# Decoder block with selective scan, cross-attention and six windowed-attention layers

A Trainium2 kernel in Tile, and a series of changes to it. Each change is traced through the code, then its result is given.

The first stage interleaves Python generators that run a selective scan and a cross-attention for four batch pairs and leave one tile `x3[p]` per pair in SBUF. The second stage walks 96 windows `(d, b, tb)`: `project` forms normalised queries and keys, `turn` transposes them, `score` and `values` prepare the softmax weights and the values, and `attend` adds its result into `x3`. After the four windows of a pair, `feed_forward` for that pair is stepped beside the next windows. TensorE does matmuls and transposes into PSUM, ScalarE and VectorE evacuate them, GpSimd does elementwise work on SBUF. The order in which the generators are stepped fixes the code order, and the framework derives the waits from the tile accesses and gives a slot back after a tile's last access.

## The inputs

The reference program's inputs, by name, type and shape:

~~~text
x: float32 [8, 256, 128]
ctx_1024: float32 [8, 256, 128]
L0_attn_ln_g: float32 [128]
L0_attn_ln_b: float32 [128]
L0_attn_W_up1: float32 [256, 128]
L0_attn_conv_w: float32 [256, 1, 4]
L0_attn_conv_b: float32 [256]
L0_attn_W_ll: float32 [288, 256]
L0_attn_b_ll: float32 [288]
L0_attn_A_log: float32 [256, 16]
L0_attn_W_up2: float32 [256, 128]
L0_attn_W_down: float32 [128, 256]
L0_attn_b_down: float32 [128]
L0_xattn_ln_l_w: float32 [128]
L0_xattn_ln_l_b: float32 [128]
L0_xattn_ln_c_w: float32 [128]
L0_xattn_ln_c_b: float32 [128]
L0_xattn_Wq: float32 [128, 1024]
L0_xattn_Wkv: float32 [128, 2048]
L0_xattn_Wo: float32 [1024, 128]
L0_xattn_bo: float32 [128]
L0_ffn_Wqkv: float32 [6, 128, 3072]
L0_ffn_q_scale: float32 [6, 64]
L0_ffn_k_scale: float32 [6, 64]
L0_ffn_Wo: float32 [6, 1024, 128]
L0_ffn_ln_g: float32 [6, 128]
L0_ffn_ln_b: float32 [6, 128]
L0_ffn_W1: float32 [6, 128, 682]
L0_ffn_b1: float32 [6, 682]
L0_ffn_W2: float32 [6, 341, 128]
L0_ffn_b2: float32 [6, 128]
~~~

## The kernel

This version passes the check below.

~~~python
from contextlib import ExitStack
import numpy as np
import concourse.bass as bass
import concourse.tile as tile
from concourse import mybir
from concourse._compat import with_exitstack
FP = mybir.dt.float32
FR = mybir.dt.float32r
AF = mybir.ActivationFunctionType
ALU = mybir.AluOpType
AX = mybir.AxisListType
P = 128
B, S, D = 8, 256, 128
NPAIR = B // 2
TP = 2 * S
EPS = 1e-5
DI, NS, KC = 256, 16, 4
H, HD = 16, 64
INNER = H * HD
NHB = INNER // P
CLIP = 11.0
LAG = 26
EXP_CLIP = float(np.exp(-CLIP)), float(np.exp(CLIP))
DEPTH = 6
W = 32
NW = S // W
QK_SCALE = 8.0
DFF = int(D * 4 * 2 / 3)
FB = [(0, 128), (128, 128), (256, DFF - 256)]
NEG = -1.0e30
LN_EXP = "natural_log_exp_and_others"
GELU, SILU = "gelu_and_others", "silu_and_others"
_COLS = [
    ("ssm_g", 1), ("ssm_b", 1), ("ssm_bd", 1), ("lat_w", 1), ("lat_b", 1), ("ctx_w", 1),
    ("ctx_b", 1), ("bo", 1), ("conv_w", 2 * KC), ("conv_b", 2), ("b_dt", 2), ("b_bc", 1),
    ("a_log", 2 * NS), ("ff_g", DEPTH), ("ff_b", DEPTH), ("ff_b2", DEPTH), ("ff_b1", DEPTH * 6),
]
_OFF, NCOL = {}, 0
for _n, _w in _COLS:
    _OFF[_n] = NCOL
    NCOL += _w
@with_exitstack
def decoder_kernel(ctx: ExitStack, tc: tile.TileContext, a: dict, out: bass.AP):
    nc = tc.nc
    V, A, G, T = nc.vector, nc.scalar, nc.gpsimd, nc.tensor
    keep = ctx.enter_context(tc.tile_pool(name="keep", bufs=1))
    xp = ctx.enter_context(tc.tile_pool(name="xp", bufs=1))
    drp = ctx.enter_context(tc.tile_pool(name="drp", bufs=1, space=bass.MemoryType.DRAM))
    def ps_big(name):
        return psb.tile([P, 1024], FP, tag="big", name=name)
    def ps_s(name):
        return ps.tile([P, 512], FP, tag="s", name=name)
    ident = keep.tile([P, P], FP, name="ident")
    nc.sync.dma_start(out=ident, in_=a["c_ident"])
    cols = keep.tile([P, NCOL], FP, name="cols")
    nc.sync.dma_start(out=cols, in_=a["cols"])
    mean_w = keep.tile([P, P], FP, name="mean_w")
    G.memset(mean_w, 1.0 / D)
    table = {"set": None, "load": None, "users": []}
    def behind(i, j):
        tc.add_manual_dep(
            i.ins, j.ins.name,
            mybir.DependencyInfo(mybir.DependencyClass.NoSync, mybir.DependencyReason.DATA),
            reason="table",
        )
    def act(o, i, func, sets, **kw):
        if table["set"] not in sets:
            load = A.preload_act_table_set(sets[0])
            for u in table["users"]:
                behind(load, u)
            table.update(set=sets[0], load=load, users=[load])
        ins = A.activation(o, i, func, **kw)
        behind(ins, table["load"])
        table["users"].append(ins)
    def ln(o, i, **kw):
        act(o, i, AF.Ln, [LN_EXP], **kw)
    def exp(o, i, **kw):
        act(o, i, AF.Exp, [LN_EXP], **kw)
    def col(name, i=0, n=P):
        o = _OFF[name] + i
        return cols[:n, o : o + 1]
    def rstd(var):
        v = keep.tile([P, 4], FP, name="ln_v", bufs=2)
        V.tensor_scalar(v, var, EPS, None, ALU.add)
        y = keep.tile([P, 4], FP, name="ln_rs", bufs=2)
        ln(y, v)
        exp(y, y, scale=-0.5)
        V.tensor_tensor(v, v, y, ALU.mult)
        V.scalar_tensor_tensor(v, v, -0.5, y, ALU.mult, ALU.mult)
        V.scalar_tensor_tensor(y, v, 1.5, y, ALU.add, ALU.mult)
        return y
    def layernorm_steps(x, dst, g=None, b=None):
        mu = ps_s("ln_mu")
        T.matmul(mu, lhsT=mean_w, rhs=x, start=True, stop=True)
        xc = lnp.tile([P, TP], FP, name="ln_xc")
        V.tensor_tensor(xc, x, mu, ALU.subtract)
        sq = lnp.tile([P, TP], FP, name="ln_sq", bufs=1)
        A.activation(sq, xc, AF.Square)
        yield
        var = ps_s("ln_var")
        for j in range(4):
            T.matmul(
                var[:, j : j + 1], lhsT=sq[:, j * P : (j + 1) * P], rhs=mean_w[:, 0:1],
                start=True, stop=True,
            )
        rs = rstd(var[:, 0:4])
        yield
        bc = ps_s("ln_bc")
        for j in range(4):
            T.matmul(
                bc[:, j * P : (j + 1) * P], lhsT=rs[:, j : j + 1].to_broadcast([P, P]), rhs=ident,
                start=True, stop=True,
            )
        if g is None:
            V.tensor_tensor(dst, xc, bc, ALU.mult)
        else:
            V.scalar_tensor_tensor(dst, xc, g, bc, ALU.mult, ALU.mult)
            if b is not None:
                V.tensor_scalar(dst, dst, b, None, ALU.add)
    def tokens_norm(t, dst):
        st = lnp.tile([P, 4, 6], FP, name="bn_st")
        mv = lnp.tile([P, 4, 2], FP, name="bn_mv")
        for j in range(4):
            V.bn_stats(st[:, j, :], t[:, j, :])
            V.bn_aggr(mv[:, j, :], st[:, j, :])
        rs = rstd(mv[:, :, 1])
        for j in range(4):
            V.tensor_scalar(
                dst[:, j, :], t[:, j, :], mv[:, j, 0:1], rs[:, j : j + 1], ALU.subtract, ALU.mult
            )
    def turned(t, name):
        tp = ps_s(name)
        for j in range(4):
            T.transpose(tp[:, j * P : (j + 1) * P], t[:, j, :], ident)
        return tp
    def load_tokens(src, p):
        t_in = lnp.tile([P, 4, D], FP, name="t_in")
        nc.sync.dma_start(
            out=t_in, in_=src[2 * p : 2 * p + 2].rearrange("b (c q) d -> q (b c) d", q=P)
        )
        return t_in
    def split(hi, lo, raw, b=0.0):
        A.activation(hi, raw, AF.Identity, bias=b)
        if isinstance(b, float):
            V.tensor_tensor(lo, raw, hi.bitcast(FP), ALU.subtract)
        else:
            V.scalar_tensor_tensor(lo, raw, b, hi.bitcast(FP), ALU.add, ALU.subtract)
    def matmul3(o, lhsT, rhs, start=True, stop=True):
        (lh, ll), (rh, rl) = lhsT, rhs
        T.matmul(o, lhsT=lh, rhs=rh, start=start, stop=False)
        T.matmul(o, lhsT=lh, rhs=rl, start=False, stop=False)
        T.matmul(o, lhsT=ll, rhs=rh, start=False, stop=stop)
    def run(*gens):
        for g in gens:
            for _ in g:
                pass
    x2_d = [drp.tile([P, TP], FP, name=f"x2_d{p}") for p in range(NPAIR)]
    def new_x(p):
        return xp.tile([P, TP], FP, tag=f"x{p}", name=f"x{p}")
    x1 = [None] * NPAIR
    x2 = [None] * NPAIR
    early = ctx.enter_context(ExitStack())
    lnp = early.enter_context(tc.tile_pool(name="lnp", bufs=2))
    wp = early.enter_context(tc.tile_pool(name="s1w", bufs=1))
    sp = early.enter_context(tc.tile_pool(name="s1", bufs=2))
    ps = early.enter_context(tc.tile_pool(name="s1q", bufs=4, space=bass.MemoryType.PSUM))
    pe = early.enter_context(tc.tile_pool(name="s1p", bufs=1, space=bass.MemoryType.PSUM))
    w_up1 = wp.tile([P, DI], FP, name="w_up1")
    nc.sync.dma_start(out=w_up1, in_=a["w_up1T"])
    w_ll = wp.tile([P, 2, DI + 2 * NS], FP, name="w_ll")
    nc.sync.dma_start(out=w_ll, in_=a["w_llT"].rearrange("(k p) e -> p k e", p=P))
    w_up2 = wp.tile([P, DI], FP, name="w_up2")
    nc.sync.dma_start(out=w_up2, in_=a["w_up2T"])
    w_dn = wp.tile([P, 2, D], FP, name="w_dn")
    nc.sync.dma_start(out=w_dn, in_=a["w_downT"].rearrange("(k p) e -> p k e", p=P))
    aa = wp.tile([P, 2 * NS], FP, name="aa")
    exp(aa, cols[:, _OFF["a_log"] : _OFF["a_log"] + 2 * NS])
    V.tensor_scalar(aa, aa, -1.0, None, ALU.mult)
    ia = wp.tile([P, 2 * NS], FP, name="ia")
    V.reciprocal(ia, aa)
    pre_out = {}
    def pre(p):
        t_in = load_tokens(a["x"], p)
        x = sp.tile([P, TP], FP, name="x0")
        A.copy(x, turned(t_in, "t_ps"))
        tokens_norm(t_in, t_in)
        yield
        xn = sp.tile([P, TP], FP, name="xn", bufs=1)
        A.activation(
            xn, turned(t_in, "tn_ps"), AF.Identity, scale=col("ssm_g"), bias=col("ssm_b")
        )
        yield
        xm = sp.tile([P, 2, TP], FP, name="xm")
        gate = sp.tile([P, 2, TP], FP, name="gate")
        dt = sp.tile([P, 2, TP], FP, name="dt")
        accs = []
        for h in range(2):
            up_ps = ps_s("up_ps")
            T.matmul(up_ps, lhsT=w_up1[:, h * P : (h + 1) * P], rhs=xn, start=True, stop=True)
            up = sp.tile([P, 2, S + KC - 1], FP, name="up", bufs=1)
            G.memset(up[:, :, 0 : KC - 1], 0.0)
            A.copy(up[:, :, KC - 1 :], up_ps.rearrange("p (b s) -> p b s", b=2))
            acc = sp.tile([P, 2, S], FP, name="conv")
            V.tensor_scalar(acc, up[:, :, 0:S], col("conv_w", h * KC), None, ALU.mult)
            for k in range(1, KC):
                V.scalar_tensor_tensor(
                    acc, up[:, :, k : k + S], col("conv_w", h * KC + k), acc, ALU.mult, ALU.add
                )
            accs.append(acc)
            yield
        yield
        yield
        for h in range(2):
            g_ps = ps_s("g_ps")
            T.matmul(g_ps, lhsT=w_up2[:, h * P : (h + 1) * P], rhs=xn, start=True, stop=True)
            act(gate[:, h, :], g_ps, AF.Silu, [SILU])
            act(
                xm[:, h, :], accs[h].rearrange("p b s -> p (b s)"), AF.Silu, [SILU],
                bias=col("conv_b", h),
            )
        yield
        bc_ps = ps_s("bc_ps")
        for k in range(2):
            T.matmul(
                bc_ps[: 2 * NS], lhsT=w_ll[:, k, DI:], rhs=xm[:, k, :],
                start=(k == 0), stop=(k == 1),
            )
        bc = sp.tile([2 * NS, TP], FP, tag="z", name="bc", bufs=1)
        A.activation(bc, bc_ps[: 2 * NS], AF.Identity, bias=col("b_bc", 0, 2 * NS))
        bc_d = drp.tile([2, NS, TP], FP, name=f"bc_d{p}")
        nc.sync.dma_start(out=bc_d.rearrange("i n t -> (i n) t"), in_=bc)
        yield
        for h in range(2):
            d_ps = ps_s("d_ps")
            for k in range(2):
                T.matmul(
                    d_ps, lhsT=w_ll[:, k, h * P : (h + 1) * P], rhs=xm[:, k, :],
                    start=(k == 0), stop=(k == 1),
                )
            z = sp.tile([P, TP], FP, tag="z", name="z", bufs=1)
            A.activation(z, d_ps, AF.Identity, bias=col("b_dt", h))
            e = sp.tile([P, TP], FP, name="ez", bufs=1)
            A.activation(e, z, AF.Abs)
            exp(e, e, scale=-1.0)
            ln(e, e, bias=1.0)
            V.scalar_tensor_tensor(dt[:, h, :], z, 0.0, e, ALU.max, ALU.add)
            yield
        pre_out[p] = x, xm, gate, dt, bc_d
    def scan(p):
        x, xm, gate, dt, bc_d = pre_out.pop(p)
        y = sp.tile([P, 2, TP], FP, name="y", bufs=1)
        for n in range(NS):
            bcast = sp.tile([P, 2, TP], FP, name="bcast", bufs=3)
            nc.sync.dma_start(
                out=bcast, in_=bc_d[:, n, :].unsqueeze(0).to_broadcast([P, 2, TP])
            )
            ab = sp.tile([P, 2, TP], FP, name="ab")
            u = sp.tile([P, 2, TP], FP, name="u")
            for h in range(2):
                c = h * NS + n
                exp(ab[:, h, :], dt[:, h, :], scale=aa[:, c : c + 1])
                V.scalar_tensor_tensor(
                    u[:, h, :], xm[:, h, :], ia[:, c : c + 1], bcast[:, 0, :], ALU.mult, ALU.mult
                )
            V.scalar_tensor_tensor(u, ab, -1.0, u, ALU.add, ALU.mult)
            V.memset(ab.rearrange("p h (b s) -> p (h b) s", b=2)[:, :, 0:1], 0.0)
            hs = sp.tile([P, 2, TP], FP, name="hs", bufs=2)
            V.tensor_tensor_scan(
                hs.rearrange("p h t -> p (h t)"), ab.rearrange("p h t -> p (h t)"),
                u.rearrange("p h t -> p (h t)"), 0.0, ALU.mult, ALU.add,
            )
            cs = bcast[:, 1, :].unsqueeze(1).to_broadcast([P, 2, TP])
            G.tensor_tensor(hs if n else y, hs, cs, ALU.mult)
            if n:
                G.tensor_tensor(y, y, hs, ALU.add)
            yield
        yg = gate
        V.tensor_tensor(yg, y, gate, ALU.mult)
        d_ps = ps_s("dn_ps")
        for h in range(2):
            T.matmul(d_ps, lhsT=w_dn[:, h, :], rhs=yg[:, h, :], start=(h == 0), stop=(h == 1))
        r = sp.tile([P, TP], FP, tag="r", name="r", bufs=1)
        A.activation(r, d_ps, AF.Identity, bias=col("ssm_bd"))
        V.scalar_tensor_tensor(r, x, 2.0, r, ALU.mult, ALU.add)
        t = sp.tile([P, TP], FP, name="x1", bufs=2)
        yield from layernorm_steps(r, t)
        x1[p] = t
    def split_weight(src, name, n):
        hi = wp.tile([P, n], FR, name=name + "h")
        lo = wp.tile([P, n], FR, name=name + "l")
        for c in range(0, n, 512):
            raw = sp.tile([P, 512], FP, tag="w2", name="raw", bufs=3)
            nc.sync.dma_start(out=raw, in_=src[:, c : c + 512])
            split(hi[:, c : c + 512], lo[:, c : c + 512], raw)
        return hi, lo
    def part(w, c, n):
        return w[0][:, c : c + n], w[1][:, c : c + n]
    wx = {}
    def cross_weights():
        wx["kv"] = split_weight(a["L0_xattn_Wkv"], "wkv", 2 * INNER)
        yield
        wx["q"] = split_weight(a["L0_xattn_Wq"], "wq", INNER)
        wo = wp.tile([P, NHB, D], FP, name="wo2")
        nc.sync.dma_start(out=wo, in_=a["L0_xattn_Wo"].rearrange("(k p) e -> p k e", p=P))
        wx["o"] = wo
    cross = {}
    def context(p):
        t_in = load_tokens(a["ctx_1024"], p)
        tokens_norm(t_in, t_in)
        yield
        cf = sp.tile([P, TP], FP, tag="cf", name="cf", bufs=1)
        A.activation(cf, turned(t_in, "tn_ps"), AF.Identity, scale=col("ctx_w"), bias=col("ctx_b"))
        cn = [sp.tile([P, TP], FR, name=f"cn{i}") for i in range(2)]
        split(*cn, cf)
        yield
        v = sp.tile([P, 4, H, HD + 1], FP, name="v2")
        G.memset(v[:, :, :, HD : HD + 1], 1.0)
        for j in range(4):
            for i in range(2):
                pr = ps_s("pv_ps")
                matmul3(pr, part(cn, j * P, P), part(wx["kv"], INNER + i * 512, 512))
                A.copy(
                    v[:, j, i * 8 : (i + 1) * 8, 0:HD], pr.rearrange("p (h d) -> p h d", h=8)
                )
            yield
        cross[p] = cn, v
    def weights(p, hb, b):
        la = cross[p, "la"]
        if b == 0:
            qk = []
            for nm, w, src in (("q", wx["q"], la), ("k", wx["kv"], cross[p][0])):
                pr = ps_s("qk2_ps")
                matmul3(pr, part(w, hb * P, P), src)
                t = sp.tile([P, TP], FP, name=nm + "T2")
                A.activation(t, pr, AF.Copy, scale=HD**-0.5 if nm == "q" else 1.0)
                qk.append(t)
            cross[p, "qk"] = qk
        q, k = cross[p, "qk"]
        got = []
        for e in range(2):
            r = slice(e * HD, (e + 1) * HD)
            s_ps = pe.tile([P, 2, S], FP, name="s2_ps", bufs=2)
            for kb in range(2):
                k0 = b * S + kb * P
                T.matmul(
                    s_ps[:, kb, :], lhsT=k[r, k0 : k0 + P], rhs=q[r, b * S : (b + 1) * S],
                    start=True, stop=True,
                )
            w = sp.tile([P, 2, S], FP, tag="w2", name="w2", bufs=3)
            exp(w, s_ps)
            V.tensor_scalar(w, w, EXP_CLIP[1], EXP_CLIP[0], ALU.min, ALU.max)
            got.append(w)
        return got
    def attend2(p, hb, b, ws):
        v = cross[p][1]
        if b == 0:
            cross[p, "oT"] = sp.tile([P, TP], FP, name="oT2", bufs=1)
        oT = cross[p, "oT"]
        o_ps = pe.tile([P, 512], FP, name="o2_ps")
        o4 = o_ps[:, : 4 * (HD + 1)].rearrange("p (q e d) -> p q e d", q=2, e=2)
        for qb in range(2):
            for e in range(2):
                for kb in range(2):
                    T.matmul(
                        o4[:, qb, e, :], lhsT=ws[e][:, kb, qb * P : (qb + 1) * P],
                        rhs=v[:, b * 2 + kb, 2 * hb + e, :], start=(kb == 0), stop=(kb == 1),
                    )
        den = sp.tile([P, 2, 2, 1], FP, name="den2", bufs=2)
        V.reciprocal(den, o4[:, :, :, HD : HD + 1])
        on = sp.tile([P, 2, 2, HD], FP, name="on2")
        V.tensor_tensor(on, o4[:, :, :, 0:HD], den.to_broadcast([P, 2, 2, HD]), ALU.mult)
        return on, oT
    def out2(p, hb, b, on, oT):
        t_ps = ps_s("t2_ps")
        for qb in range(2):
            T.transpose(
                t_ps[:, qb * P : (qb + 1) * P], on[:, qb].rearrange("p e d -> p (e d)"), ident
            )
        A.copy(oT[:, b * S : (b + 1) * S], t_ps[:, :S])
        if b == 1:
            if hb == 0:
                cross[p, "y"] = pe.tile([P, TP], FP, name="y2_ps")
            T.matmul(
                cross[p, "y"], lhsT=wx["o"][:, hb, :], rhs=oT, start=(hb == 0), stop=(hb == NHB - 1)
            )
    def latents(p):
        lf = sp.tile([P, TP], FP, tag="cf", name="lf", bufs=1)
        yield from layernorm_steps(x1[p], lf, col("lat_w"))
        la = [sp.tile([P, TP], FR, name=f"la{i}", bufs=1) for i in range(2)]
        split(*la, lf, col("lat_b"))
        cross[p, "la"] = la
    def cross_attention(p):
        todo = [(p, hb, b) for hb in range(NHB) for b in range(2)]
        ws, late = weights(*todo[0]), None
        yield
        for i, t in enumerate(todo):
            cur, ws = ws, (weights(*todo[i + 1]) if i + 1 < len(todo) else None)
            o = attend2(*t, cur)
            if late:
                out2(*late)
            late = (*t, *o)
            yield
        out2(*late)
    def after_cross(p):
        r = sp.tile([P, TP], FP, name="r2", bufs=1)
        V.scalar_tensor_tensor(r, cross[p, "y"], col("bo"), x1[p], ALU.add, ALU.add)
        t = new_x(p)
        yield from layernorm_steps(r, t)
        nc.sync.dma_start(out=x2_d[p], in_=t)
        x2[p] = t
    def chain(*gens):
        for g in gens:
            yield from g() if callable(g) else g
    def crosses():
        for p in range(NPAIR):
            while (p, "la") not in cross:
                yield
            side = chain(after_cross(p - 1) if p else iter(()), context(p + 1) if p + 1 < NPAIR else iter(()))
            for n, _ in enumerate(cross_attention(p)):
                yield
                next(side, None)
            run(side)
        run(after_cross(NPAIR - 1))
    def ssms():
        for p in range(NPAIR):
            nxt = pre(p + 1) if p + 1 < NPAIR else iter(())
            for n, _ in enumerate(scan(p)):
                yield
                if n >= 3:
                    next(nxt, None)
            run(nxt)
            ready.append(p)
    run(pre(0))
    side = chain(cross_weights(), context(0))
    ready = []
    ssm, crs, lat = ssms(), crosses(), iter(())
    live, n = True, 0
    while live or ready or n < 200:
        live = next(ssm, live) is not live
        if next(lat, lat) is lat and ready:
            lat = latents(ready.pop(0))
            next(lat)
        if n >= 4 and next(side, side) is side and n >= LAG:
            next(crs, None)
        n += 1
    run(side, lat, crs)
    early.close()
    with ExitStack() as st:
        cp = st.enter_context(tc.tile_pool(name="s3c", bufs=1))
        wp = st.enter_context(tc.tile_pool(name="s3w", bufs=1))
        sp = st.enter_context(tc.tile_pool(name="s3", bufs=2))
        fp = st.enter_context(tc.tile_pool(name="s3f", bufs=1))
        ps = st.enter_context(tc.tile_pool(name="s3p", bufs=2, space=bass.MemoryType.PSUM))
        psb = st.enter_context(tc.tile_pool(name="s3b", bufs=3, space=bass.MemoryType.PSUM))
        rot = cp.tile([P, 4, 2, HD], FP, name="rot")
        nc.sync.dma_start(out=rot, in_=a["c_rot"])
        mask = cp.tile([P, 2, 2 * W], FP, name="mask")
        nc.sync.dma_start(out=mask, in_=a["c_mask"])
        zero = cp.tile([W, NHB * (HD + 1)], FP, name="zero")
        G.memset(zero, 0.0)
        vts = [cp.tile([P, 2, NHB, HD + 1], FP, name=f"vt{i}") for i in range(3)]
        for t in vts:
            G.memset(t[:, :, :, HD : HD + 1], 1.0)
        x3 = x2
        wts = {}
        def load_steps(d):
            sc = wp.tile([P, 4, HD], FP, name="sc")
            for i, src in enumerate((a["L0_ffn_q_scale"], a["L0_ffn_k_scale"])):
                row = src[d : d + 1, :]
                nc.sync.dma_start(out=sc[:, 2 * i, :], in_=row.to_broadcast([P, HD]))
                for u in range(2):
                    nc.sync.dma_start(
                        out=sc[:, 2 * i + 1, u * 32 : (u + 1) * 32],
                        in_=row[:, (1 - u) * 32 : (2 - u) * 32].to_broadcast([P, 32]),
                    )
            tab = wp.tile([P, 4, 2, HD], FP, name="tab", bufs=2)
            V.tensor_tensor(tab, rot, sc.unsqueeze(2).to_broadcast([P, 4, 2, HD]), ALU.mult)
            qkv = []
            for c in range(6):
                raw = wp.tile([P, 512], FP, name="raw", bufs=3)
                nc.sync.dma_start(out=raw, in_=a["L0_ffn_Wqkv"][d][:, c * 512 : (c + 1) * 512])
                hi = wp.tile([P, 512], FR, name=f"wh{c}")
                lo = wp.tile([P, 512], FR, name=f"wl{c}")
                split(hi, lo, raw)
                qkv.append((hi, lo))
            w1 = wp.tile([P, 2 * DFF], FP, name="w1")
            nc.sync.dma_start(out=w1, in_=a["L0_ffn_W1"][d])
            w1h = wp.tile([P, 2 * DFF], FR, name="w1h")
            w1l = wp.tile([P, 2 * DFF], FR, name="w1l")
            wo = wp.tile([P, NHB, D], FP, name="wo3")
            nc.sync.dma_start(out=wo, in_=a["L0_ffn_Wo"][d].rearrange("(k p) e -> p k e", p=P))
            w2 = wp.tile([P, 3, D], FP, name="w2")
            nc.sync.dma_start(
                out=w2[:, 0:2, :], in_=a["L0_ffn_W2"][d][0:256].rearrange("(k p) e -> p k e", p=P)
            )
            nc.sync.dma_start(out=w2[: DFF - 256, 2, :], in_=a["L0_ffn_W2"][d][256:DFF])
            split(w1h, w1l, w1)
            wts[d] = (qkv, tab, wo, (w1h, w1l), w2)
        def shifted(x, hi, lo):
            x4 = x.rearrange("p (b s) -> p b s", b=2)
            h4 = hi.rearrange("p (b s) -> p b s", b=2)
            l4 = lo.rearrange("p (b s) -> p b s", b=2)
            G.memset(h4[HD:, :, 0:1].bitcast(FP), 0.0)
            G.memset(l4[HD:, :, 0:1].bitcast(FP), 0.0)
            for r, o in ((slice(0, HD), 0), (slice(HD, P), 1)):
                src = x4[r, :, : S - o]
                A.copy(h4[r, :, o:], src)
                V.tensor_tensor(l4[r, :, o:], src, h4[r, :, o:].bitcast(FP), ALU.subtract)
        state = {}
        def project_part(d, b, tb, c, name):
            hi, lo = state["xs", d, b // 2]
            t0 = (b % 2) * S + tb * P
            xh, xl = hi[:, t0 : t0 + P], lo[:, t0 : t0 + P]
            pr = ps_big(name)
            for i in range(2):
                o = pr[:, i * 512 : (i + 1) * 512]
                wh, wl = wts[d][0][2 * c + i]
                T.matmul(o, lhsT=xh, rhs=wh, start=True, stop=False)
                T.matmul(o, lhsT=xh, rhs=wl, start=False, stop=False)
                T.matmul(o, lhsT=xl, rhs=wh, start=False, stop=True)
            return pr
        def project(d, b, tb):
            if b == 0 and tb == 0:
                load_steps(d)
            if b % 2 == 0 and tb == 0:
                hi = sp.tile([P, TP], FR, name="xs_hi")
                lo = sp.tile([P, TP], FR, name="xs_lo")
                shifted(x3[b // 2], hi, lo)
                state["xs", d, b // 2] = hi, lo
            tab = wts[d][1]
            yield
            yield
            ss = sp.tile([P, 2, H], FP, name="ss")
            ms, sqs = [], []
            for c in range(2):
                pr = project_part(d, b, tb, c, "qk_ps")
                sq = sp.tile([P, H, HD], FP, name="sq", bufs=2)
                A.activation(sq.rearrange("p h d -> p (h d)"), pr, AF.Square)
                m = sp.tile([P, H, HD], FP, name="qk", bufs=4)
                cs = tab[:, 2 * c, tb, :].unsqueeze(1).to_broadcast([P, H, HD])
                V.tensor_tensor(m, pr.rearrange("p (h d) -> p h d", h=H), cs, ALU.mult)
                n = sp.tile([P, H, 2, 32], FP, name="qk_sw", bufs=2)
                sn = tab[:, 2 * c + 1, tb, :].rearrange("p (u d) -> p u d", u=2)
                V.tensor_tensor(
                    n, pr.rearrange("p (h u d) -> p h u d", h=H, u=2)[:, :, ::-1, :],
                    sn.unsqueeze(1).to_broadcast([P, H, 2, 32]), ALU.mult,
                )
                sqs.append(sq)
                G.tensor_tensor(m, m, n.rearrange("p h u d -> p h (u d)"), ALU.add)
                ms.append(m)
                yield
            for c in range(2):
                V.tensor_reduce(ss[:, c, :], sqs[c], AX.X, ALU.add)
            y = sp.tile([P, 2, H], FP, name="rn")
            t = sp.tile([P, 2, H], FP, name="rt")
            V.tensor_scalar(ss, ss, 1e-24, None, ALU.max)
            ln(y, ss)
            exp(y, y, scale=-0.5)
            V.tensor_tensor(t, ss, y, ALU.mult)
            V.scalar_tensor_tensor(t, t, -0.5, y, ALU.mult, ALU.mult)
            V.scalar_tensor_tensor(y, t, 1.5, y, ALU.add, ALU.mult)
            for c in range(2):
                n = y[:, c, :].unsqueeze(2).to_broadcast([P, H, HD])
                G.tensor_tensor(ms[c], ms[c], n, ALU.mult)
            state[d, b, tb] = {"qk": ms}
            yield
        def values(d, b, tb):
            pr = project_part(d, b, tb, 2, "v_ps")
            vt = vts[state.setdefault("nv", 0) % 3]
            state["nv"] += 1
            A.copy(
                vt[:, :, :, 0:HD].rearrange("p e g d -> p g e d"),
                pr.rearrange("p (g e d) -> p g e d", g=NHB, e=2),
            )
            vv = sp.tile([P, 4, NHB * (HD + 1)], FP, name="vv")
            v2 = vt.rearrange("p e g d -> p e (g d)")
            prev = state["v"][P - W :] if tb else None
            for e in range(2):
                r = e * HD
                nc.sync.dma_start(
                    out=vv[r : r + W, 0, :], in_=prev[:, e, :] if tb else zero
                )
                nc.sync.dma_start(out=vv[r + W : r + HD, 0, :], in_=v2[0:W, e, :])
                for w in range(1, 4):
                    nc.sync.dma_start(
                        out=vv[r : r + HD, w, :], in_=v2[(w - 1) * W : (w + 1) * W, e, :]
                    )
            state["v"] = v2
            state[d, b, tb]["vv"] = vv
        def turn(d, b, tb):
            got = state[d, b, tb]
            qT = sp.tile([P, NHB, P], FP, name="qT3")
            kT = sp.tile([P, NHB, W + P], FP, name="kT3")
            if tb:
                G.tensor_copy(kT[:, :, 0:W], state["kT"][:, :, P : P + W])
            else:
                G.memset(kT[:, :, 0:W], 0.0)
            state["kT"] = kT
            for dst, t in ((kT[:, :, W:], got["qk"][1]), (qT, got["qk"][0])):
                t_ps = ps_big("qkT_ps")
                for hb in range(NHB):
                    T.transpose(
                        t_ps[:, hb * P : (hb + 1) * P],
                        t[:, 2 * hb : 2 * hb + 2, :].rearrange("p h d -> p (h d)"), ident,
                    )
                A.copy(dst, t_ps.rearrange("p (k t) -> p k t", k=NHB))
                yield
            got["qT"], got["kT"] = qT, kT
        def score(d, b, tb):
            got = state[d, b, tb]
            qT, kT = got["qT"], got["kT"]
            s_ps = ps_big("s3_ps").rearrange("p (e c) -> p e c", e=2)
            for hb in range(NHB):
                for e in range(2):
                    r = slice(e * HD, (e + 1) * HD)
                    for w in range(4):
                        T.matmul(
                            s_ps[w * W : (w + 1) * W, e, hb * HD : (hb + 1) * HD],
                            lhsT=qT[r, hb, w * W : (w + 1) * W],
                            rhs=kT[r, hb, w * W : (w + 2) * W], start=True, stop=True,
                            tile_position=(e * HD, w * W),
                        )
            pw = sp.tile([P, NHB, 2, 2 * W], FP, name="pw")
            mk = mask[:, tb, :].unsqueeze(1).unsqueeze(1).to_broadcast([P, 2, NHB, 2 * W])
            V.tensor_tensor(
                pw.rearrange("p h e k -> p e h k"), s_ps.rearrange("p e (h k) -> p e h k", h=NHB),
                mk, ALU.add,
            )
            pf = pw.rearrange("p h e k -> p (h e) k")
            mx = sp.tile([P, H], FP, name="mx")
            V.tensor_reduce(mx, pf, AX.X, ALU.max)
            G.tensor_tensor(pf, pf, mx.unsqueeze(2).to_broadcast([P, H, 2 * W]), ALU.subtract)
            exp(pf, pf)
            got["pw"] = pw
        def attend(d, b, tb):
            got = state.pop((d, b, tb))
            pw, vv = got["pw"], got["vv"]
            t_ps = ps_big("pT_ps")
            for hb in range(NHB):
                T.transpose(
                    t_ps[:, hb * P : (hb + 1) * P], pw[:, hb].rearrange("p e k -> p (e k)"), ident
                )
            pT = sp.tile([P, NHB, P], FP, name="pT")
            A.copy(pT.rearrange("p h q -> p (h q)"), t_ps)
            yield
            if tb == 0:
                state["oT"] = sp.tile([P, NHB, S], FP, name="oT3", bufs=1)
            oT = state["oT"]
            ons = []
            for g in range(2):
                o_ps = ps_big("o3_ps").rearrange("p (e c) -> p e c", e=2)
                for i in range(4):
                    hb = 4 * g + i
                    for e in range(2):
                        r = slice(e * HD, (e + 1) * HD)
                        for w in range(4):
                            T.matmul(
                                o_ps[w * W : (w + 1) * W, e, i * (HD + 1) : (i + 1) * (HD + 1)],
                                lhsT=pT[r, hb, w * W : (w + 1) * W],
                                rhs=vv[r, w, hb * (HD + 1) : (hb + 1) * (HD + 1)],
                                start=True, stop=True, tile_position=(e * HD, w * W),
                            )
                o4 = o_ps[:, :, : 4 * (HD + 1)].rearrange("p e (i d) -> p e i d", i=4)
                den = sp.tile([P, 2, 4, 1], FP, name="den3")
                V.reciprocal(den, o4[:, :, :, HD : HD + 1])
                on = sp.tile([P, 4, 2, HD], FP, name="on3")
                V.tensor_tensor(
                    on.rearrange("p i e d -> p e i d"), o4[:, :, :, 0:HD],
                    den.to_broadcast([P, 2, 4, HD]), ALU.mult,
                )
                ons.append(on)
                yield
            for g in range(2):
                t_ps = ps_s("oT_ps")
                for i in range(4):
                    T.transpose(
                        t_ps[:, i * P : (i + 1) * P], ons[g][:, i].rearrange("p e d -> p (e d)"), ident
                    )
                A.copy(
                    oT[:, 4 * g : 4 * g + 4, tb * P : (tb + 1) * P],
                    t_ps.rearrange("p (i q) -> p i q", i=4),
                )
                yield
            if tb:
                wo = wts[d][2]
                y_ps = ps_s("y3_ps")
                for hb in range(NHB):
                    T.matmul(
                        y_ps[:, :S], lhsT=wo[:, hb, :], rhs=oT[:, hb, :],
                        start=(hb == 0), stop=(hb == NHB - 1),
                    )
                x = x3[b // 2][:, (b % 2) * S : (b % 2 + 1) * S]
                V.tensor_tensor(x, x, y_ps[:, :S], ALU.add)
        def feed_forward(d, p):
            w1h, w1l = wts[d][3]
            w2 = wts[d][4]
            x = x3[p]
            xs = fp.tile([P, 2, S], FP, name="fxs")
            x4 = x.rearrange("p (b s) -> p b s", b=2)
            G.memset(xs[HD:, :, 0:1], 0.0)
            V.tensor_copy(xs[:HD], x4[:HD])
            A.copy(xs[HD:, :, 1:], x4[HD:, :, : S - 1])
            yield
            xf = xs.rearrange("p b s -> p (b s)")
            mu = ps_s("ln_mu")
            T.matmul(mu, lhsT=mean_w, rhs=xf, start=True, stop=True)
            xc = fp.tile([P, TP], FP, name="fxc")
            V.tensor_tensor(xc, xf, mu, ALU.subtract)
            sq = xf
            A.activation(sq, xc, AF.Square)
            yield
            var = ps_s("ln_var")
            for j in range(4):
                T.matmul(
                    var[:, j : j + 1], lhsT=sq[:, j * P : (j + 1) * P], rhs=mean_w[:, 0:1],
                    start=True, stop=True,
                )
            rs = rstd(var[:, 0:4])
            yield
            bc = ps_s("ln_bc")
            for j in range(4):
                T.matmul(
                    bc[:, j * P : (j + 1) * P], lhsT=rs[:, j : j + 1].to_broadcast([P, P]),
                    rhs=ident, start=True, stop=True,
                )
            V.scalar_tensor_tensor(xc, xc, col("ff_g", d), bc, ALU.mult, ALU.mult)
            xh = fp.tile([P, TP], FR, name="fxh")
            xl = fp.tile([P, TP], FR, name="fxl")
            A.activation(xh, xc, AF.Identity, bias=col("ff_b", d))
            V.scalar_tensor_tensor(
                xl, xc, col("ff_b", d), xh.bitcast(FP), ALU.add, ALU.subtract
            )
            yield
            hh = fp.tile([P, 3, TP], FP, name="fh")
            def up(o, i, j):
                f0, n = FB[j]
                c = slice(i * DFF + f0, i * DFF + f0 + n)
                T.matmul(o[:n], lhsT=w1h[:, c], rhs=xh, start=True, stop=False)
                T.matmul(o[:n], lhsT=w1h[:, c], rhs=xl, start=False, stop=False)
                T.matmul(o[:n], lhsT=w1l[:, c], rhs=xh, start=False, stop=True)
            g01 = ps_big("f_ps")
            g2 = ps_s("fg_ps")
            gates = [g01[:, :TP], g01[:, TP:], g2]
            for j in range(3):
                up(gates[j], 1, j)
            gt = fp.tile([P, 3, TP], FP, name="fg")
            for j, (f0, n) in enumerate(FB):
                act(
                    gt[:n, j, :], gates[j][:n], AF.Gelu, [GELU],
                    bias=col("ff_b1", d * 6 + 3 + j, n),
                )
            yield
            for j, (f0, n) in enumerate(FB):
                pr = ps_s("fa_ps")
                up(pr, 0, j)
                V.scalar_tensor_tensor(
                    hh[:n, j, :], pr[:n], col("ff_b1", d * 6 + j, n), gt[:n, j, :],
                    ALU.add, ALU.mult,
                )
                yield
            y_ps = ps_s("f2_ps")
            for j, (f0, n) in enumerate(FB):
                T.matmul(y_ps, lhsT=w2[:n, j, :], rhs=hh[:n, j, :], start=(j == 0), stop=(j == 2))
            V.scalar_tensor_tensor(x, y_ps, col("ff_b2", d), x, ALU.add, ALU.add)
        seq = [(d, b, tb) for d in range(DEPTH) for b in range(B) for tb in range(2)]
        last = len(seq)
        ff = iter(())
        FF_STEPS = (2, 2, 2, 9)
        run(project(*seq[0]), project(*seq[1]), turn(*seq[0]), project(*seq[2]), turn(*seq[1]))
        values(*seq[0])
        score(*seq[0])
        for n in range(last):
            if n and n % 4 == 0:
                ff = feed_forward(seq[n - 1][0], seq[n - 1][1] // 2)
            ahead = project(*seq[n + 3]) if n + 3 < last else iter(())
            back = attend(*seq[n])
            turns = turn(*seq[n + 2]) if n + 2 < last else iter(())
            next(ahead, None)
            if n + 1 < last:
                score(*seq[n + 1])
            next(ahead, None)
            next(ahead, None)
            next(back)
            if n + 1 < last:
                values(*seq[n + 1])
            next(back)
            next(ahead, None)
            next(back)
            run(ahead)
            next(turns, None)
            next(back)
            run(turns)
            run(back)
            for _ in range(FF_STEPS[n % 4]):
                next(ff, None)
        run(feed_forward(seq[-1][0], seq[-1][1] // 2))
    lnp = ctx.enter_context(tc.tile_pool(name="lnp", bufs=2))
    ps = ctx.enter_context(tc.tile_pool(name="s4p", bufs=4, space=bass.MemoryType.PSUM))
    for p in range(NPAIR):
        x_in = lnp.tile([P, TP], FP, name="x_in")
        nc.sync.dma_start(out=x_in, in_=x2_d[p])
        V.tensor_tensor(x3[p], x3[p], x_in, ALU.add)
        tp = turned(x3[p].rearrange("p (j q) -> p j q", j=4), "st_ps")
        ot = lnp.tile([P, 4, D], FP, name="st_o")
        tokens_norm(tp.rearrange("p (j q) -> p j q", j=4), ot)
        nc.sync.dma_start(
            out=out[2 * p : 2 * p + 2].rearrange("b (c q) d -> q (b c) d", q=P), in_=ot
        )
def _constants():
    f = np.float32
    t = np.arange(S, dtype=f)
    half = np.arange(0, HD, 2, dtype=f)
    inv_freq = (f(1.0) / f(10000.0) ** (half / f(HD))).astype(f)
    freqs = t[:, None] * inv_freq[None, :]
    freqs = np.concatenate([freqs, freqs], -1)
    base = ((half + f(0.4 * HD)) / f(1.4 * HD)).astype(f)
    power = (t - S // 2) / f(W // 2)
    scale = base[None, :] ** power[:, None]
    scale = np.concatenate([scale, scale], -1)
    cos, sin = np.cos(freqs), np.sin(freqs)
    sin = np.concatenate([-sin[:, : HD // 2], sin[:, HD // 2 :]], -1)
    rot = np.stack(
        [cos * scale * f(QK_SCALE), sin * scale * f(QK_SCALE), cos / scale, sin / scale]
    ).astype(f)
    rot = rot.reshape(4, 2, P, HD).transpose(2, 0, 1, 3)
    w, i = np.arange(4)[:, None, None, None], np.arange(W)[None, :, None, None]
    tb, j = np.arange(2)[:, None], np.arange(2 * W)
    seen = (i <= j) & (j <= i + W) & ((w > 0) | (tb > 0) | (j >= W))
    mask = np.where(seen, f(0.0), f(NEG)).astype(f).reshape(P, 2, 2 * W)
    return {
        "c_ident": np.eye(P, dtype=f),
        "c_rot": np.ascontiguousarray(rot),
        "c_mask": np.ascontiguousarray(mask),
    }
def _columns(i):
    def halves(v):
        return v.reshape(2, P, -1).transpose(1, 0, 2).reshape(P, -1)
    def pad(v):
        return np.pad(v, [(0, P - v.shape[0]), (0, 0)])
    b1 = [
        pad(np.asarray(i["L0_ffn_b1"])[d, u * DFF + f0 : u * DFF + f0 + n, None])
        for d in range(DEPTH) for u in range(2) for f0, n in FB
    ]
    parts = {
        "ssm_g": i["L0_attn_ln_g"][:, None], "ssm_b": i["L0_attn_ln_b"][:, None],
        "ssm_bd": i["L0_attn_b_down"][:, None],
        "lat_w": i["L0_xattn_ln_l_w"][:, None], "lat_b": i["L0_xattn_ln_l_b"][:, None],
        "ctx_w": i["L0_xattn_ln_c_w"][:, None], "ctx_b": i["L0_xattn_ln_c_b"][:, None],
        "bo": i["L0_xattn_bo"][:, None],
        "conv_w": halves(i["L0_attn_conv_w"].reshape(DI, KC)),
        "conv_b": halves(i["L0_attn_conv_b"]), "b_dt": halves(i["L0_attn_b_ll"][:DI]),
        "b_bc": pad(i["L0_attn_b_ll"][DI:, None]), "a_log": halves(i["L0_attn_A_log"]),
        "ff_g": i["L0_ffn_ln_g"].T, "ff_b": i["L0_ffn_ln_b"].T, "ff_b2": i["L0_ffn_b2"].T,
        "ff_b1": np.concatenate(b1, 1),
    }
    return np.ascontiguousarray(np.concatenate([parts[n] for n, _ in _COLS], 1))
_AS_IS = [
    "x", "ctx_1024", "L0_xattn_Wq", "L0_xattn_Wkv", "L0_xattn_Wo", "L0_ffn_Wqkv",
    "L0_ffn_q_scale", "L0_ffn_k_scale", "L0_ffn_Wo", "L0_ffn_W1", "L0_ffn_W2",
]
_TRANSPOSED = {
    "w_up1T": "L0_attn_W_up1", "w_llT": "L0_attn_W_ll", "w_up2T": "L0_attn_W_up2",
    "w_downT": "L0_attn_W_down",
}
def kernel(**inputs):
    import concourse.bacc as _bacc
    from concourse.bass_utils import run_bass_kernel_spmd as _run
    inputs = {k: np.asarray(v) for k, v in inputs.items()}
    arrays = {k: np.ascontiguousarray(inputs[k]) for k in _AS_IS}
    arrays |= {k: np.ascontiguousarray(inputs[v].T) for k, v in _TRANSPOSED.items()}
    arrays |= _constants()
    arrays["cols"] = _columns(inputs)
    nc = _bacc.Bacc("TRN2", target_bir_lowering=False, num_devices=1)
    aps = {
        k: nc.dram_tensor(f"in_{k}", v.shape, FP, kind="ExternalInput").ap()
        for k, v in arrays.items()
    }
    out = nc.dram_tensor("out_0", (B, S, D), FP, kind="ExternalOutput").ap()
    with tile.TileContext(nc) as tc:
        decoder_kernel(tc, aps, out)
    r = _run(nc, [{f"in_{k}": v for k, v in arrays.items()}], core_ids=[0])
    return r.results[0]["out_0"]
~~~

## The check

Each version is built for the chip and then run in the instruction-level simulator with its race detector on. The run must end, and the outputs must be finite and agree with the reference within bounds. A version can fail by a data race (a PSUM bank conflict among them), a semaphore race, a deadlock, NaN or inf, wrong values, a read of memory that it has not written, or a refusal by the build. The simulator fills memory that was never written with NaN and refuses most reads of bytes that still belong to an earlier tile. Tile gives a tile its slot at its first write; tiles of one tag take their slots in the order in which the code first writes them, while other ready work may be reordered; a deadlock over slots is found when the kernel is built.

## Change 1, to the kernel above

~~~diff
--- before.py
+++ after.py
@@ -458,7 +458,7 @@
         nc.sync.dma_start(out=mask, in_=a["c_mask"])
         zero = cp.tile([W, NHB * (HD + 1)], FP, name="zero")
         G.memset(zero, 0.0)
-        vts = [cp.tile([P, 2, NHB, HD + 1], FP, name=f"vt{i}") for i in range(3)]
+        vts = [cp.tile([P, 2, NHB, HD + 1], FP, name=f"vt{i}") for i in range(2)]
         for t in vts:
             G.memset(t[:, :, :, HD : HD + 1], 1.0)
         x3 = x2
@@ -536,7 +536,7 @@
                 pr = project_part(d, b, tb, c, "qk_ps")
                 sq = sp.tile([P, H, HD], FP, name="sq", bufs=2)
                 A.activation(sq.rearrange("p h d -> p (h d)"), pr, AF.Square)
-                m = sp.tile([P, H, HD], FP, name="qk", bufs=4)
+                m = sp.tile([P, H, HD], FP, name="qk", bufs=6)
                 cs = tab[:, 2 * c, tb, :].unsqueeze(1).to_broadcast([P, H, HD])
                 V.tensor_tensor(m, pr.rearrange("p (h d) -> p h d", h=H), cs, ALU.mult)
                 n = sp.tile([P, H, 2, 32], FP, name="qk_sw", bufs=2)
@@ -566,7 +566,7 @@
             yield
         def values(d, b, tb):
             pr = project_part(d, b, tb, 2, "v_ps")
-            vt = vts[state.setdefault("nv", 0) % 3]
+            vt = vts[state.setdefault("nv", 0) % 2]
             state["nv"] += 1
             A.copy(
                 vt[:, :, :, 0:HD].rearrange("p e g d -> p g e d"),
@@ -765,34 +765,35 @@
         seq = [(d, b, tb) for d in range(DEPTH) for b in range(B) for tb in range(2)]
         last = len(seq)
         ff = iter(())
-        FF_STEPS = (2, 2, 2, 9)
-        run(project(*seq[0]), project(*seq[1]), turn(*seq[0]), project(*seq[2]), turn(*seq[1]))
+        back = iter(())
+        FF_STEPS = (9, 2, 2, 2)
+        run(project(*seq[0]), project(*seq[1]), turn(*seq[0]), project(*seq[2]), turn(*seq[1]), project(*seq[3]))
         values(*seq[0])
         score(*seq[0])
         for n in range(last):
-            if n and n % 4 == 0:
-                ff = feed_forward(seq[n - 1][0], seq[n - 1][1] // 2)
-            ahead = project(*seq[n + 3]) if n + 3 < last else iter(())
-            back = attend(*seq[n])
+            if n and n % 4 == 1 and n > 1:
+                ff = feed_forward(seq[n - 2][0], seq[n - 2][1] // 2)
+            ahead = project(*seq[n + 4]) if n + 4 < last else iter(())
             turns = turn(*seq[n + 2]) if n + 2 < last else iter(())
+            before, back = back, attend(*seq[n])
             next(ahead, None)
             if n + 1 < last:
                 score(*seq[n + 1])
+            run(before)
             next(ahead, None)
             next(ahead, None)
             next(back)
             if n + 1 < last:
                 values(*seq[n + 1])
+            next(turns, None)
             next(back)
+            run(turns)
             next(ahead, None)
             next(back)
             run(ahead)
-            next(turns, None)
-            next(back)
-            run(turns)
-            run(back)
             for _ in range(FF_STEPS[n % 4]):
                 next(ff, None)
+        run(back, ff)
         run(feed_forward(seq[-1][0], seq[-1][1] // 2))
     lnp = ctx.enter_context(tc.tile_pool(name="lnp", bufs=2))
     ps = ctx.enter_context(tc.tile_pool(name="s4p", bufs=4, space=bass.MemoryType.PSUM))
~~~

The change runs `project` four windows ahead, finishes each `attend` in the following iteration, starts `feed_forward` one window later, cuts `vts` to two tiles and gives `qk` six slots. Two things are to be checked: whether `x3[p]` has its attention residual before `feed_forward` reads it and the result before the next layer's `project`, and whether the `qk`, `vts` and `oT3` buffers suffice for the windows in flight.

`run(before)` in iteration n finishes `attend(*seq[n - 1])`, which for `tb` 1 ends in `V.tensor_tensor(x, x, y_ps[:, :S], ALU.add)`. A pair owns windows 4k to 4k+3, so its last residual is issued in iteration 4k+4, and its `feed_forward` is created at 4k+5. That generator has 8 yields and ends on its ninth call; `FF_STEPS` gives it 2, 2, 2 and 9 calls in iterations 4k+5 to 4k+8. The next layer's `shifted` for the pair runs at 4k+12, since its first window is 4k+16. The generator started at n = 93 gets 6 calls; `run(back, ff)` issues the last pair's final residual and completes that generator, and the last pair's own `feed_forward` runs after it. Both orders on `x3[p]` hold.

When `project(*seq[n + 4])` writes, only windows n+2, n+3 and n+4 own `qk` tiles, two each: six slots. `values` for window n+1 fills one of the `vts` and, when `tb` is 1, copies rows from the other, which window n+2 rewrites later in the code. For even n, one `oT3` is written in iterations n+1 and n+2 and read in n+2; the next is first written in n+3. One slot suffices.

Verdict: it passes the check.

Result: the version passed the check.

## Change 2, on top of change 1

~~~diff
--- before.py
+++ after.py
@@ -458,7 +458,7 @@
         nc.sync.dma_start(out=mask, in_=a["c_mask"])
         zero = cp.tile([W, NHB * (HD + 1)], FP, name="zero")
         G.memset(zero, 0.0)
-        vts = [cp.tile([P, 2, NHB, HD + 1], FP, name=f"vt{i}") for i in range(2)]
+        vts = [cp.tile([P, 2, NHB, HD + 1], FP, name=f"vt{i}") for i in range(3)]
         for t in vts:
             G.memset(t[:, :, :, HD : HD + 1], 1.0)
         x3 = x2
@@ -663,7 +663,7 @@
                 o4 = o_ps[:, :, : 4 * (HD + 1)].rearrange("p e (i d) -> p e i d", i=4)
                 den = sp.tile([P, 2, 4, 1], FP, name="den3")
                 V.reciprocal(den, o4[:, :, :, HD : HD + 1])
-                on = sp.tile([P, 4, 2, HD], FP, name="on3")
+                on = sp.tile([P, 4, 2, HD], FP, name="on3", bufs=4)
                 V.tensor_tensor(
                     on.rearrange("p i e d -> p e i d"), o4[:, :, :, 0:HD],
                     den.to_broadcast([P, 2, 4, HD]), ALU.mult,
~~~

The change allocates three `vts` tiles instead of two, leaving the index in `values` modulo 2, and gives `on3` four slots. Two things are to be checked: whether `values` leaves the tile behind `state["v"]` intact until the next window has copied its last rows, and whether all pools open in this stage, with the larger `vts` and `on3`, fit in an SBUF partition.

`vts[state.setdefault("nv", 0) % 2]` selects index 0 or 1, so windows alternate between two tiles. For window n+1, `A.copy` fills one of them, and `prev = state["v"][P - W :]` names the other, from which two DMAs copy the last 32 rows when `tb` is 1. That other tile is rewritten by the `A.copy` of window n+2, later in the code and tracked behind the DMAs. The rows stay intact.

A `vts` tile holds 2·8·65 floats, 4,160 bytes per partition, and an `on3` tile 2,048. With every tile rounded up to 32 bytes, `keep` takes 1,600 bytes, `xp` 8,192, `s3c` 17,120 with three `vts`, `s3w` 49,728, and `s3` 117,952 with six `qk` and four `on3`. That is 194,592.

`s3f` is the last SBUF pool opened in this stage and needs four tiles of 2,048 and two of 6,144, which is 20,480. The sum is 215,072. The Trainium skill's page "SBUF — State Buffer" leaves about 208 KiB of a partition usable, about 212,800 bytes. `s3f` cannot be placed.

Verdict: the build refuses it.

Result: the version was refused by the build.

~~~text
ValueError: Not enough space for pool "s3f" with 20 kb per partition, max_allocated=0 in MemoryType.SB. There was 17.8125 kb per partition left
  Pool allocated at kernel.py:452
  line 881, in kernel: decoder_kernel(tc, aps, out)
~~~

## Change 3, on top of change 1

~~~diff
--- before.py
+++ after.py
@@ -663,7 +663,7 @@
                 o4 = o_ps[:, :, : 4 * (HD + 1)].rearrange("p e (i d) -> p e i d", i=4)
                 den = sp.tile([P, 2, 4, 1], FP, name="den3")
                 V.reciprocal(den, o4[:, :, :, HD : HD + 1])
-                on = sp.tile([P, 4, 2, HD], FP, name="on3")
+                on = sp.tile([P, 4, 2, HD], FP, name="on3", bufs=4)
                 V.tensor_tensor(
                     on.rearrange("p i e d -> p e i d"), o4[:, :, :, 0:HD],
                     den.to_broadcast([P, 2, 4, HD]), ALU.mult,
~~~

The change gives the `on3` tile in `attend` four slots instead of the pool's two. Two things are to be checked: whether all pools open in this stage still fit in an SBUF partition with two more `on3` slots, and whether the `oT_ps` transposes, run an iteration later, read the `on3` tiles that their own `attend` wrote.

One `on3` tile holds 4·2·64 floats, 2,048 bytes per partition, so two more slots add 4,096. With every tile rounded up to 32 bytes, `keep` takes 1,600 bytes, `xp` 8,192, `s3c` 12,960 with two `vts`, `s3w` 49,728, `s3` 117,952 with six `qk` and four `on3`, and `s3f` 20,480. The sum is 210,912. The Trainium skill's page "SBUF — State Buffer" gives about 208 KiB usable per partition, about 212,800 bytes, so all of them fit.

Each `attend` call has its own list `ons`. Its second and third `next(back)` in iteration n write two `on3` tiles and append them there. In iteration n+1, `run(before)` resumes that same generator, and `T.transpose` reads `ons[g]`, the very tiles it appended. This comes ahead of the first `next(back)` of the new `attend`, whose own two tiles are written after it in the code. A slot is held until its tile's last access, so the new pair can use the other two of four slots and the values read are the right ones.

Verdict: it passes the check.

Result: the version passed the check.

## Change 4, on top of change 3

~~~diff
--- before.py
+++ after.py
@@ -791,9 +791,12 @@
             next(ahead, None)
             next(back)
             run(ahead)
+            next(turns, None)
+            next(back)
+            run(turns)
+            run(back)
             for _ in range(FF_STEPS[n % 4]):
                 next(ff, None)
-        run(back, ff)
         run(feed_forward(seq[-1][0], seq[-1][1] // 2))
     lnp = ctx.enter_context(tc.tile_pool(name="lnp", bufs=2))
     ps = ctx.enter_context(tc.tile_pool(name="s4p", bufs=4, space=bass.MemoryType.PSUM))
~~~

The change steps `turns` and drains `back` at the end of each iteration, and removes `run(back, ff)` after the loop. Two things are to be checked: whether each `attend` gets its steps in order and adds its residual to `x3` exactly once, and whether every `feed_forward` generator started in the loop reaches its final update of `x3[p]`.

`attend` has five yields. Three `next(back)` calls take it through both `on3` tiles, the added `next(back)` does the first `oT` copy, and the added `run(back)` does the second copy and, for `tb` 1, the residual add. `turns` is already exhausted by the first `run(turns)`, so the added steps on it do nothing. In the next iteration `run(before)` meets a finished generator. Every residual is added once and in order.

`feed_forward` has eight yields and reaches `V.scalar_tensor_tensor(x, y_ps, col("ff_b2", d), x, ALU.add, ALU.add)` on its ninth call. `FF_STEPS` is `(9, 2, 2, 2)` and generators start at n % 4 == 1, so each but the last gets 2, 2, 2 and then 9 calls. The last one in the loop starts at n = 93 for `seq[91]`, layer 5, batches 4 and 5. Iterations 93, 94 and 95 give it six calls, which end after the first `hh` block.

The loop stops there, and the line that follows runs only a new generator for `seq[-1]`, batches 6 and 7. Batches 4 and 5 go to the output without their last feed-forward term, so their values are wrong.

Verdict: it gives wrong values.

Result: the version gave wrong values.

~~~text
output 0 (8, 256, 128): relative error 1.686e-01 (under 2e-2 is asked for); farthest at (5, 244, 62): -1.8925861120224 for -0.14362779259681702
~~~

## Change 5, to the kernel above

~~~diff
--- before.py
+++ after.py
@@ -765,8 +765,9 @@
         seq = [(d, b, tb) for d in range(DEPTH) for b in range(B) for tb in range(2)]
         last = len(seq)
         ff = iter(())
-        FF_STEPS = (2, 2, 2, 9)
-        run(project(*seq[0]), project(*seq[1]), turn(*seq[0]), project(*seq[2]), turn(*seq[1]))
+        back = iter(())
+        FF_STEPS = (9, 2, 2, 2)
+        run(project(*seq[0]), project(*seq[1]), turn(*seq[0]), project(*seq[2]), turn(*seq[1]), project(*seq[3]))
         values(*seq[0])
         score(*seq[0])
         for n in range(last):
~~~

The change adds an empty `back` iterator, sets `FF_STEPS` to `(9, 2, 2, 2)` and runs `project(*seq[3])` before the loop, whose own calls stay as they were. Two things are to be checked: whether the four `qk` slots and the `state` entry for `seq[3]` stay valid when the loop projects that window, and whether each `feed_forward` completes, on a finished `x3[p]`, before it is replaced.

`project(*seq[n + 3])` at n = 0 projects `seq[3]` a second time. Before the loop, `turn` has consumed the `qk` tiles of windows 0 and 1, so the four slots hold window 2 and the first copy of window 3. That copy's last access is `G.tensor_tensor(ms[c], ms[c], n, ALU.mult)` in its own `project`, after which its two slots are free for the second copy. `state[d, b, tb] = {"qk": ms}` then replaces the entry during iteration 0. `turn` reads that entry in iteration 1 and `values` adds `vv` in iteration 2, so both work on the second, equal projection.

`run(back)` in iteration 4k-1 finishes the `attend` of a pair's last window, including its add into `x3[p]`. `feed_forward` for the pair is created at n = 4k. It has eight yields and ends on the ninth call, and `FF_STEPS[0]` is 9, so it completes in that same iteration. The replacement comes at 4k+4, and the next layer's `shifted` on this pair at 4k+9. The last pair has its own `run` after the loop.

Verdict: it passes the check.

Result: the version passed the check.

## Change 6, to the kernel above

~~~diff
--- before.py
+++ after.py
@@ -663,7 +663,7 @@
                 o4 = o_ps[:, :, : 4 * (HD + 1)].rearrange("p e (i d) -> p e i d", i=4)
                 den = sp.tile([P, 2, 4, 1], FP, name="den3")
                 V.reciprocal(den, o4[:, :, :, HD : HD + 1])
-                on = sp.tile([P, 4, 2, HD], FP, name="on3")
+                on = sp.tile([P, 4, 2, HD], FP, name="on3", bufs=4)
                 V.tensor_tensor(
                     on.rearrange("p i e d -> p e i d"), o4[:, :, :, 0:HD],
                     den.to_broadcast([P, 2, 4, HD]), ALU.mult,
~~~

The change gives the `on3` tile in `attend` four slots instead of the pool's two, with the schedule untouched. Two things are to be checked: whether both `on3` tiles of an `attend` hold their values until its `oT_ps` transposes have read them, and whether all pools open in this stage fit in an SBUF partition with two more `on3` slots.

Within one `attend`, the loop `for g in range(2)` writes two `on3` tiles with `V.tensor_tensor` and appends them to `ons`. The next loop's `T.transpose` calls read `ons[0]` and then `ons[1]` into `oT_ps`. `run(back)` finishes these reads in the same iteration, ahead in the code of the following window's `attend`. A tile keeps its slot until its last access, and the read waits on the tracked write. With four slots the following window's two tiles can take the other two, so neither value is lost.

An `on3` tile is 4·2·64 floats, 2,048 bytes per partition, so the change adds 4,096. With every tile rounded up to 32 bytes, `keep` takes 1,600 bytes, `xp` 8,192, `s3c` 17,120 with three `vts`, `s3w` 49,728, `s3` 109,760 with four `qk` and four `on3`, and `s3f` 20,480. Together that is 206,880. The Trainium skill's page "SBUF — State Buffer" leaves about 208 KiB usable, about 212,800 bytes, so every pool fits.

Verdict: it passes the check.

Result: the version passed the check.

## Change 7, on top of change 3

~~~diff
--- before.py
+++ after.py
@@ -779,7 +779,6 @@
             next(ahead, None)
             if n + 1 < last:
                 score(*seq[n + 1])
-            run(before)
             next(ahead, None)
             next(ahead, None)
             next(back)
~~~

The change removes `run(before)` from the loop, leaving the assignment to `before` and the closing `run(back, ff)` in place. Two things are to be checked: whether every `attend` is driven through its `oT` copies and residual add before `feed_forward` reads `x3[p]`, and whether both `tb` halves of `oT3` are written before a `y3_ps` matmul reads them.

`before, back = back, attend(*seq[n])` replaces the generator in every iteration, and each one receives three `next(back)` calls. The third stops at the yield after the second `on3` tile. The copies into `oT` and `V.tensor_tensor(x, x, y_ps[:, :S], ALU.add)` lie beyond it. Windows 0 to 94 therefore never reach them, and `feed_forward` reads `x3[p]` without their residuals.

The last generator, for `seq[95]` with `tb` 1, is driven on by `run(back, ff)`. Its `oT` is the tile that `seq[94]`, with `tb` 0, put into `state["oT"]`. The two `A.copy` calls write columns `tb * P : (tb + 1) * P`, which is 128 to 255. Columns 0 to 127 belonged to the copies of `seq[94]`, whose generator was dropped at its third yield.

The `y3_ps` matmul then takes `rhs=oT[:, hb, :]`, all 256 columns. Half of that read is of bytes this `oT3` never received, in SBUF that the closed first-stage pools had used. The missing residuals would show only when outputs are compared, so this read is met first.

Verdict: it reads memory that it has not written, or goes out of bounds.

Result: the version read memory that it had not written, or went out of bounds.

~~~text
RuntimeError: Attempt to read data for sbuf tensor oT3_29346 (id: 3022) accessed memory that's potentially conflicting with
  - v2_3195 (line 316, id: 634)
~~~
